# A change to a kernel

A Trainium2 kernel in raw Bass. Each change is traced through the code before it is run; then its result is given, and at the end why.

## The inputs

From the reference program:

~~~python
kernel_name = 'mk_rec_standalone_d1_rec_r8_d56f49'
~~~

The reference program's inputs, by name, type and shape:

~~~text
r_feature_vals: float32 [1024, 39]
r_feature_ids: int32 [1024, 39]
L0_rec_emb: float32 [125000, 16]
L0_rec_bias_emb: float32 [125000, 1]
L0_rec_cin_W0: float32 [200, 1521]
L0_rec_cin_b0: float32 [200]
L0_rec_cin_W1: float32 [200, 3900]
L0_rec_cin_b1: float32 [200]
L0_rec_cin_W2: float32 [200, 3900]
L0_rec_cin_b2: float32 [200]
L0_rec_dnn_W0: float32 [400, 624]
L0_rec_dnn_b0: float32 [400]
L0_rec_dnn_W1: float32 [400, 400]
L0_rec_dnn_b1: float32 [400]
L0_rec_fc_W: float32 [1, 800]
L0_rec_fc_b: float32 [1]
~~~

## The kernel

This version passes the check below.

~~~python
from contextlib import ExitStack
import concourse.bass as bass
from concourse import mybir
P = 128
BATCH = 1024
FIELDS = 39
DIM = 16
VOCAB = 125000
EMB_COLS = DIM + 1
OUTS = 200
HID = 100
DNN = 400
TILES = BATCH // P
CHUNKS = TILES * DIM
SHIFTS = FIELDS // 2 + 1
PAIRS = SHIFTS * FIELDS
X_ROW = FIELDS + SHIFTS - 1
K_LAYER = [PAIRS, HID * FIELDS, HID * FIELDS]
KT = [-(-(k + 1) // P) for k in K_LAYER]
KT_ALL = sum(KT)
COL0 = [P * sum(KT[:n]) for n in range(3)]
QUARTER = 32
H_QUARTER = HID // 4
Q_COLS = QUARTER * KT[1]
GROUP = 4
GROUPS = [-(-k // GROUP) for k in KT]
RING = 4
PIECES = [1, 4, 4]
HSPLIT = [-(-(2 * GROUP * QUARTER * j) // FIELDS) for j in range(4)] + [H_QUARTER]
WHOLE = [None, 6, 3]
assert 4 * Q_COLS == P * KT[1] == P * KT[2] and H_QUARTER * FIELDS < Q_COLS
DENSE_K = [FIELDS * DIM, DNN]
ROWS = [[P] * k for k in KT] + [[min(P, k - t) for t in range(0, k, P)] for k in DENSE_K]
SIZE = [GROUP, GROUP, GROUP, 2, GROUP]
GROUPS += [-(-len(ROWS[job]) // SIZE[job]) for job in (3, 4)]
FIRST, SECOND = 3, 4
DKT = len(ROWS[FIRST]) + len(ROWS[SECOND])
STAGE = 1000
STAGES = 8
F32 = mybir.dt.float32
F32R = mybir.dt.float32r
I32 = mybir.dt.int32
ALU = mybir.AluOpType
ACT = mybir.ActivationFunctionType
AX_X = mybir.AxisListType.X
SPLIT_GROUPS = [GROUPS[0], GROUPS[1] - 1, GROUPS[2] - 1]
STEP = sum(SPLIT_GROUPS)
LAST = CHUNKS - 1
DENSE_STEP = GROUPS[FIRST] + GROUPS[SECOND]
CIN_GROUPS = STEP * CHUNKS
assert STEP % RING == 0 and DENSE_STEP % RING == 0
def first_group(i):
    return 2 * SPLIT_GROUPS[0] + SPLIT_GROUPS[1] + STEP * (i - 1)
def dense_group(i):
    return CIN_GROUPS + GROUPS[FIRST] + DENSE_STEP * (i - 1)
SLOT = first_group(1) % RING
DENSE_SLOT = dense_group(1) % RING
def groups_of(job, c):
    return [(job, c, q) for q in range(GROUPS[job])]
def whole(job, q):
    return job in (1, 2) and q == WHOLE[job]
def splits_in(groups):
    return sum(1 for job, c, q in groups if not whole(job, q))
def step_groups(i):
    l0, l1 = groups_of(0, i + 1), groups_of(1, i)
    return l0[:1] + l1[:3] + l0[1:] + l1[3:] + groups_of(2, i - 1)
L0_DONE = 4
L1_DONE = 9
def dense_groups(i):
    return groups_of(FIRST, i) + groups_of(SECOND, i - 1)
def group_tiles(job, q):
    return range(SIZE[job] * q, min(SIZE[job] * (q + 1), len(ROWS[job])))
def group_parts(job, q):
    parts = []
    for t in group_tiles(job, q):
        at = (t % SIZE[job]) * P
        if parts and parts[-1][0] == ROWS[job][t]:
            parts[-1] = (parts[-1][0], slice(parts[-1][1].start, at + P))
        else:
            parts.append((ROWS[job][t], slice(at, at + P)))
    return parts
def weights_at(layer, t):
    before = sum(KT[n] - (GROUP if WHOLE[n] is not None else 0) for n in range(layer))
    skipped = WHOLE[layer] is not None and t >= GROUP * (WHOLE[layer] + 1)
    return (before + t - (GROUP if skipped else 0)) * 2 * OUTS
def start_groups():
    return groups_of(0, 0) + groups_of(0, 1) + groups_of(1, 0)
def is_first(c):
    return isinstance(c, int) and c == 0
def tail_groups():
    return groups_of(1, LAST) + groups_of(2, LAST - 1) + groups_of(2, LAST) + groups_of(FIRST, 0) + dense_groups(1)
def rec_kernel(nc, x_store, vals, ids, table, w0_ab, w0_ba, w1, w2, d0, d0_b, d1, d1_b, fc_w, fc_b, out):
    with ExitStack() as ctx:
        def sb(name, shape, dt):
            return ctx.enter_context(nc.sbuf_tensor(name, shape, dt))
        def sem(name):
            return ctx.enter_context(nc.semaphore(name))
        W = sb("W", [P, weights_at(2, KT[2])], F32R)
        w_whole = sb("w_whole", [P, 2, GROUP, OUTS], F32)
        x_whole = sb("x_whole", [P, 2, GROUP * P], F32)
        prods = sb("prods", [P, KT_ALL * P], F32)
        xhi = sb("xhi", [P, RING, GROUP * P], F32R)
        xlo = sb("xlo", [P, RING, GROUP * P], F32R)
        xin = sb("xin", [P, 2 * DIM * X_ROW], F32)
        xq = sb("xq", [P, 2, 4, DIM * FIELDS], F32)
        raw = sb("raw", [P, FIELDS * EMB_COLS], F32)
        val = sb("val", [P, TILES * FIELDS], F32)
        idi = sb("idi", [P, TILES * FIELDS], I32)
        idf = sb("idf", [P, TILES * FIELDS], F32)
        neg = sb("neg", [P, TILES * FIELDS], F32)
        idx = sb("idx", [P, FIELDS], I32)
        fbias = sb("fbias", [P, TILES * FIELDS], F32)
        ident = sb("ident", [P, P], F32)
        fcw = sb("fcw", [P, 2 * OUTS + DNN], F32)
        fcb = sb("fcb", [P, 1], F32)
        acc_lo = sb("acc_lo", [P, 3, OUTS], F32)
        acc_sum = sb("acc_sum", [P, 3, OUTS], F32)
        hq = [sb("h1q", [P, 4, H_QUARTER], F32), sb("h2q", [P, 4, H_QUARTER], F32)]
        spent = sb("spent", [P, 3, OUTS], F32)
        part = sb("part", [P, 3 * CHUNKS], F32)
        dense_part = sb("dense_part", [P, TILES], F32)
        sums = sb("sums", [P, 4 * TILES], F32)
        total = sb("total", [P, 3 * TILES], F32)
        score = sb("score", [P, TILES], F32)
        n0, n1 = len(ROWS[FIRST]) * DNN, len(ROWS[SECOND]) * DNN
        raw_d0 = prods[:, 0:n0].rearrange("p (k o) -> p k o", o=DNN)
        raw_d1 = prods[:, n0:n0 + n1].rearrange("p (k o) -> p k o", o=DNN)
        dense_bias = prods[:, n0 + n1:n0 + n1 + 2 * DNN]
        dense_w = W[:, 0:DKT * 2 * DNN].rearrange("p (k two o) -> p k two o", two=2, o=DNN)
        assert n0 + n1 + 2 * DNN <= COL0[2] and DKT * 2 * DNN <= weights_at(2, 0)
        dense_x = raw[:, 0:DENSE_K[0]]
        at = COL0[2]
        dense_sum = [prods[:, at:at + DNN], prods[:, at + DNN:at + 2 * DNN]]
        dense_h = prods[:, at + 2 * DNN:at + 3 * DNN]
        dense_spent = prods[:, at + 3 * DNN:at + 4 * DNN]
        def quartered_products(layer):
            return prods[:, COL0[layer]:COL0[layer] + 4 * Q_COLS].rearrange("p (q c) -> p q c", q=4)
        turn = [ctx.enter_context(nc.psum_tensor(f"turn{r}", [P, GROUP * P], F32)) for r in range(RING)]
        acc = [ctx.enter_context(nc.psum_tensor(f"acc{n}", [P, 512], F32)) for n in range(3)]
        s_small = sem("small_loaded")
        s_wwhole = sem("whole_weights_loaded")
        s_fc = sem("fc_loaded")
        s_stage = [sem(f"staged{n}") for n in range(STAGES)]
        s_wsum = sem("w0_summed")
        s_whi = sem("weights_high")
        s_wlo = sem("weights_low")
        s_pad = sem("pads_set")
        s_ident = sem("ident_set")
        s_ids = sem("ids_step")
        s_mark = sem("pool_waited")
        s_idx = sem("idx_copied")
        s_gather = sem("rows_gathered")
        s_xfirst = sem("first_inputs_scaled")
        s_xin = sem("inputs_scaled")
        s_xstore = sem("inputs_stored")
        s_xq = sem("inputs_quartered")
        s_prod = [sem(f"products{n}") for n in range(3)]
        s_turn = [sem(f"turned{n}") for n in range(5)]
        s_xhi = sem("x_high")
        s_xlo = sem("x_low")
        s_mm = sem("split_group_multiplied")
        s_mmw = [None, sem("whole_group1_multiplied"), sem("whole_group2_multiplied")]
        s_acclo = [sem(f"acc_low_copied{n}") for n in range(3)]
        s_acc = [sem(f"acc_summed{n}") for n in range(5)]
        s_hq = [sem("h1_quartered"), sem("h2_quartered")]
        s_dot = [sem(f"fc_dotted{n}") for n in range(3)]
        s_draw = sem("dense_raw_loaded")
        s_dwhi = sem("dense_weights_high")
        s_dwlo = sem("dense_weights_low")
        s_dx = sem("dense_x_copied")
        s_dh = sem("dense_hidden")
        s_ddot = sem("dense_dotted")
        s_fin = sem("final_step")
        s_out = sem("output_stored")
        block = ctx.enter_context(nc.Block())
        per = STAGE // OUTS
        pieces = []
        for layer, src in ((0, w0_ab), (1, w1), (2, w2)):
            for t0, t1 in ([(0, KT[0])] if layer == 0 else
                           [(0, GROUP * WHOLE[layer]), (GROUP * (WHOLE[layer] + 1), KT[layer])]):
                for t in range(t0, t1, per):
                    n = min(per, t1 - t)
                    pieces.append((src, t, weights_at(layer, t), n, "first" if layer == 0 else "whole"))
                    if layer == 0:
                        pieces.append((w0_ba, t, weights_at(layer, t), n, "second"))
        splits = [i for i, p in enumerate(pieces) if p[4] != "first"]
        def staged(i):
            return prods[:, STAGE * (i % STAGES):STAGE * (i % STAGES) + pieces[i][3] * OUTS]
        def splits_before_reuse(i):
            old = i - STAGES + (pieces[i - STAGES][4] == "first")
            return sum(1 for k in splits if k <= old)
        def split_source(i):
            return staged(i - 1 if pieces[i][4] == "second" else i).rearrange("p (k o) -> p k o", o=OUTS)
        def weight_half(i, half):
            _, _, at, n, _ = pieces[i]
            return W[:, at:at + n * 2 * OUTS].rearrange("p (k two o) -> p k two o", two=2, o=OUTS)[:, :, half, :]
        @block.sync
        def _(sp):
            sp.dma_start(idi[:], ids.rearrange("(p t) m -> p (t m)", p=P)).then_inc(s_small, 16)
            sp.dma_start(val[:], vals.rearrange("(p t) m -> p (t m)", p=P)).then_inc(s_small, 16)
            for i, (src, t, at, n, kind) in enumerate(pieces):
                if i >= STAGES:
                    sp.wait_ge(s_wlo, splits_before_reuse(i))
                sp.dma_start(staged(i).rearrange("p (k o) -> p k o", k=n),
                             src[:, t:t + n, :]).then_inc(s_stage[i % STAGES], 16)
            for n, src in ((1, w1), (2, w2)):
                sp.dma_start(w_whole[:, n - 1, :, :],
                             src[:, GROUP * WHOLE[n]:GROUP * (WHOLE[n] + 1), :]).then_inc(s_wwhole, 16)
            sp.dma_start(fcw[:], fc_w.partition_broadcast(P)).then_inc(s_fc, 16)
            sp.dma_start(fcb[:], fc_b.partition_broadcast(P)).then_inc(s_fc, 16)
            def quarter_inputs(tile, reuse):
                sp.wait_ge(s_xin, 3 * tile + 3)
                if reuse:
                    sp.wait_ge(s_prod[2], (tile - 1) * (PIECES[2] * DIM))
                sp.dma_start(x_store[bass.ds(tile * P, P), :].rearrange("p (d m) -> p d m", m=FIELDS),
                             xin[:, bass.ds((tile % 2) * (DIM * X_ROW), DIM * X_ROW)].rearrange(
                                 "p (d x) -> p d x", x=X_ROW)[:, :, 0:FIELDS]).then_inc(s_xstore, 16)
                sp.wait_ge(s_xstore, 16 * tile + 16)
                for i in range(4):
                    sp.dma_start(xq[QUARTER * i:QUARTER * (i + 1), bass.ds(tile % 2, 1), :, :].squeeze(1),
                                 x_store[bass.ds(tile * P, P), :].rearrange(
                                     "(q s) x -> s q x", q=4)).then_inc(s_xq, 16)
            sp.wait_ge(s_xfirst, 2)
            quarter_inputs(0, False)
            quarter_inputs(1, False)
            with sp.Fori(2, TILES) as tile:
                quarter_inputs(tile, True)
            sp.wait_ge(s_turn[0], GROUPS[0] * CHUNKS)
            sp.wait_ge(s_turn[1], GROUPS[1] * CHUNKS)
            sp.dma_start(raw_d0, d0).then_inc(s_draw, 16)
            sp.dma_start(raw_d1, d1).then_inc(s_draw, 16)
            sp.dma_start(dense_bias[:, 0:DNN], d0_b.partition_broadcast(P)).then_inc(s_draw, 16)
            sp.dma_start(dense_bias[:, DNN:2 * DNN], d1_b.partition_broadcast(P)).then_inc(s_draw, 16)
            def load_dense(tile):
                sp.dma_start(dense_x, x_store[bass.ds(tile * P, P), :]).then_inc(s_dx, 16)
            sp.wait_ge(s_gather, 16 * (FIELDS * TILES + sum(
                1 for m in range(FIELDS) if m * (DIM - 1) // FIELDS < 3)))
            load_dense(0)
            with sp.Fori(1, TILES) as tile:
                sp.wait_ge(s_turn[FIRST], GROUPS[FIRST] * tile)
                load_dense(tile)
            sp.wait_ge(s_fin, 6)
            sp.dma_start(out.rearrange("(p t) -> p t", p=P), score[:]).then_inc(s_out, 16)
            sp.wait_ge(s_out, 16)
        @block.gpsimd
        def _(pool):
            def waited():
                pool.sem_inc(s_mark, 1)
            def copy_idx(tile, nth):
                nc.gpsimd.tensor_copy(idx[:], idi[:, bass.ds(tile * FIELDS, FIELDS)]).then_inc(s_idx, 1)
                pool.wait_ge(s_idx, nth)
                waited()
            def gather(m):
                nc.gpsimd.indirect_dma_start(
                    out=raw[:, m * EMB_COLS:(m + 1) * EMB_COLS], out_offset=None, in_=table,
                    in_offset=bass.IndirectOffsetOnAxis(ap=idx[:, m:m + 1], axis=0)).then_inc(s_gather, 16)
            def scale_chunks(tile, first, end, done):
                rows = raw[:].rearrange("p (m d) -> p d m", d=EMB_COLS)
                v = val[:, bass.ds(tile * FIELDS, FIELDS)]
                x = xin[:, bass.ds((tile % 2) * (DIM * X_ROW), DIM * X_ROW)].rearrange("p (d x) -> p d x", x=X_ROW)
                more, n = X_ROW - FIELDS, end - first
                nc.gpsimd.tensor_tensor(x[:, first:end, 0:FIELDS], rows[:, first:end, :],
                                        v.unsqueeze(1).broadcast_to([P, n, FIELDS]), ALU.mult).then_inc(done, 1)
                nc.gpsimd.tensor_tensor(x[:, first:end, FIELDS:X_ROW], rows[:, first:end, 0:more],
                                        v[:, 0:more].unsqueeze(1).broadcast_to([P, n, more]),
                                        ALU.mult).then_inc(done, 1)
            def scale(tile, first=0):
                pool.wait_ge(s_gather, tile * (16 * FIELDS) + 16 * FIELDS)
                waited()
                scale_chunks(tile, first, DIM, s_xin)
                rows = raw[:].rearrange("p (m d) -> p d m", d=EMB_COLS)
                nc.gpsimd.tensor_tensor(fbias[:, bass.ds(tile * FIELDS, FIELDS)], rows[:, DIM, :],
                                        val[:, bass.ds(tile * FIELDS, FIELDS)], ALU.mult).then_inc(s_xin, 1)
                pool.wait_ge(s_xin, 3 * tile + 3)
                waited()
            def product0(c, tile, d, reuse):
                if reuse:
                    pool.wait_ge(s_turn[0], GROUPS[0] * c)
                    waited()
                x = xin[:, bass.ds((tile % 2) * (DIM * X_ROW) + d * X_ROW, X_ROW)]
                wrapped = bass.AP(tensor=x.tensor, offset=x.offset, ap=[list(x.ap[0]), [1, SHIFTS], [1, FIELDS]])
                nc.gpsimd.tensor_tensor(
                    prods[:, 0:PAIRS].rearrange("p (s a) -> p s a", a=FIELDS),
                    x[:, 0:FIELDS].unsqueeze(1).broadcast_to([P, SHIFTS, FIELDS]), wrapped,
                    ALU.mult).then_inc(s_prod[0], 1)
            def product(layer, c, tile, d, reuse):
                pool.wait_ge(s_hq[layer - 1], 4 * c + 4)
                waited()
                out = quartered_products(layer)
                x = xq[:].rearrange("p t q x -> p (t q) x")
                x = x[:, bass.ds((tile % 2) * 4, 4), bass.ds(d * FIELDS, FIELDS)]
                for j in range(PIECES[layer]):
                    a, b = HSPLIT[j], HSPLIT[j + 1]
                    if reuse:
                        last = min(2 * j + 3, GROUPS[layer])
                        pool.wait_ge(s_turn[layer], GROUPS[layer] * (c - 1) + last)
                        waited()
                    nc.gpsimd.tensor_tensor(
                        out[:, :, a * FIELDS:b * FIELDS].rearrange("p q (h m) -> p q h m", m=FIELDS),
                        hq[layer - 1][:, :, a:b].unsqueeze(3).broadcast_to([P, 4, b - a, FIELDS]),
                        x.unsqueeze(2).broadcast_to([P, 4, b - a, FIELDS]), ALU.mult).then_inc(s_prod[layer], 1)
            def step(k, m):
                def chunk(m):
                    return k * DIM + m, k + m // DIM, m % DIM
                product0(*chunk(m + 1), True)
                product(1, *chunk(m), True)
                product(2, *chunk(m - 1), True)
            SCALE_AT = 12
            def gathers(j):
                for m in range(FIELDS):
                    if m * (DIM - 1) // FIELDS == (j - SCALE_AT - 1) % DIM:
                        gather(m)
            nc.gpsimd.memset(ident[:], 0.0).then_inc(s_ident, 1)
            pool.wait_ge(s_ident, 1)
            nc.gpsimd.affine_select(out=ident[:], in_=ident[:], compare_op=ALU.not_equal, fill=1.0, base=0,
                                    pattern=[[-1, P]], channel_multiplier=1).then_inc(s_ident, 1)
            pool.wait_ge(s_ids, 4)
            copy_idx(0, 1)
            for m in range(FIELDS):
                gather(m)
            pool.wait_ge(s_small, 32)
            pool.wait_ge(s_gather, 16 * FIELDS)
            scale_chunks(0, 0, 1, s_xfirst)
            pool.wait_ge(s_xfirst, 2)
            pool.wait_ge(s_pad, 1)
            product0(0, 0, 0, False)
            scale(0, first=1)
            product0(1, 0, 1, True)
            copy_idx(1, 2)
            for j in range(SCALE_AT + 1, DIM):
                gathers(j)
            pool.wait_ge(s_xq, 64)
            product(1, 0, 0, 0, False)
            product0(2, 0, 2, True)
            product(1, 1, 0, 1, True)
            product(2, 0, 0, 0, False)
            with pool.Fori(0, TILES - 1) as k:
                for j in range(DIM):
                    gathers(j)
                    if j == SCALE_AT:
                        pool.wait_ge(s_xq, 64 * k + 64)
                        scale(k + 1)
                        copy_idx((k + 2) % TILES, k + 3)
                    if j == 14:
                        pool.wait_ge(s_xq, 64 * k + 128)
                    step(k, j + 2)
            with pool.Fori(2, DIM - 1) as d:
                t = TILES - 1
                product0(d + (t * DIM + 1), t, d + 1, True)
                product(1, d + t * DIM, t, d, True)
                product(2, d + (t * DIM - 1), t, d - 1, True)
            product(1, LAST, TILES - 1, DIM - 1, True)
            product(2, LAST - 1, TILES - 1, DIM - 2, True)
            product(2, LAST, TILES - 1, DIM - 1, True)
        @block.tensor
        def _(pe):
            def turn_group(n, slot, job, c, q):
                if not (isinstance(n, int) and n < RING):
                    pe.wait_ge(s_xlo, n - (RING - 1))
                if job == 0:
                    pe.wait_ge(s_prod[0], c + 1)
                elif job == FIRST:
                    pe.wait_ge(s_dx, 16 * c + 16)
                else:
                    pe.wait_ge(s_dh, c + 1)
                src = prods if job == 0 else dense_x if job == FIRST else dense_h
                for t in group_tiles(job, q):
                    rows, at = ROWS[job][t], (t % SIZE[job]) * P
                    mm = pe.transpose(turn[slot][0:rows, at:at + P], src[:, t * P:t * P + rows], ident[:])
                mm.then_inc(s_turn[job], 1)
            def multiply_group(n, slot, job, c, q):
                if whole(job, q):
                    pe.wait_ge(s_turn[job], GROUPS[job] * c + (q + 1))
                else:
                    pe.wait_ge(s_xlo, n + 1)
                bank = acc[job] if job < 3 else acc[job - 3]
                first, last = q == 0, q == GROUPS[job] - 1
                if first and not is_first(c):
                    pe.wait_ge(s_acc[job], c)
                elif first and job >= 3:
                    pe.wait_ge(s_acc[job - 3], CHUNKS)
                    pe.wait_ge(s_dwlo, 2)
                tiles = group_tiles(job, q)
                for t in tiles:
                    start, end = first and t == tiles[0], last and t == tiles[-1]
                    rows, at = ROWS[job][t], (t % SIZE[job]) * P
                    if whole(job, q):
                        mm = pe.matmul(bank[:, 0:OUTS], x_whole[:, job - 1, at:at + P],
                                       w_whole[:, job - 1, t % GROUP, :], start=False, stop=False,
                                       skip_group_check=True)
                        continue
                    hi, lo = xhi[0:rows, slot, at:at + P], xlo[0:rows, slot, at:at + P]
                    if job < 3:
                        w = W[:, weights_at(job, t):weights_at(job, t) + 2 * OUTS]
                        pe.matmul(bank[:, 0:2 * OUTS], hi, w, start=start, stop=end, skip_group_check=True)
                        mm = pe.matmul(bank[:, 0:OUTS], lo, w[:, 0:OUTS], start=False, stop=end,
                                       skip_group_check=True)
                    else:
                        k = t if job == FIRST else len(ROWS[FIRST]) + t
                        whi, wlo = dense_w[0:rows, k, 0, :], dense_w[0:rows, k, 1, :]
                        pe.matmul(bank[:, 0:DNN], hi, whi, start=start, stop=False)
                        pe.matmul(bank[:, 0:DNN], hi, wlo, start=False, stop=False)
                        mm = pe.matmul(bank[:, 0:DNN], lo, whi, start=False, stop=end)
                mm.then_inc(s_mmw[job] if whole(job, q) else s_mm, 1)
            def run(n0, slot0, groups, ahead, fresh=False, distance=2):
                following = groups + ahead
                def turn_ahead(g):
                    if g < len(following) and following[g][0] not in (1, 2):
                        before = splits_in(following[:g])
                        turn_group(n0 + before, (slot0 + before) % RING, *following[g])
                if fresh:
                    for g in range(2):
                        turn_ahead(g)
                for g in range(len(groups)):
                    turn_ahead(g + distance)
                    before = splits_in(groups[:g])
                    multiply_group(n0 + before, (slot0 + before) % RING, *groups[g])
            pe.wait_ge(s_ident, 2)
            pe.wait_ge(s_pad, 1)
            pe.wait_ge(s_wwhole, 32)
            run(0, 0, start_groups(), step_groups(1)[:2], fresh=True)
            run(first_group(1), SLOT, step_groups(1), step_groups(2)[:3], distance=3)
            with pe.Fori(2, LAST - 1) as i:
                run(first_group(i), SLOT, step_groups(i), step_groups(i + 1)[:3], distance=3)
            run(first_group(LAST - 1), SLOT, step_groups(LAST - 1), tail_groups()[:3], distance=3)
            run(first_group(LAST), SLOT, tail_groups(), dense_groups(2)[:3], distance=3)
            with pe.Fori(2, TILES - 1) as i:
                run(dense_group(i), DENSE_SLOT, dense_groups(i), dense_groups(i + 1)[:3], distance=3)
            run(dense_group(TILES - 1), DENSE_SLOT, dense_groups(TILES - 1), [], distance=3)
            run(dense_group(TILES), DENSE_SLOT, groups_of(SECOND, TILES - 1), [], fresh=True)
        @block.scalar
        def _(act):
            for s, i in enumerate(splits):
                if pieces[i][4] == "second":
                    act.wait_ge(s_wsum, s + 1)
                else:
                    act.wait_ge(s_stage[i % STAGES], 16 * (i // STAGES + 1))
                nc.scalar.activation(weight_half(i, 0), split_source(i), ACT.Copy).then_inc(s_whi, 1)
            def high(n, slot, job, c, q):
                act.wait_ge(s_turn[job], GROUPS[job] * c + (q + 1))
                if not (isinstance(n, int) and n < RING):
                    act.wait_ge(s_mm, n - (RING - 1))
                for rows, cols in group_parts(job, q):
                    op = nc.scalar.activation(xhi[0:rows, slot, cols], turn[slot][0:rows, cols], ACT.Copy)
                op.then_inc(s_xhi, 1)
            def low_copy(layer, c, n_last):
                act.wait_ge(s_mm, n_last + 1)
                if not is_first(c):
                    act.wait_ge(s_acc[layer], c)
                nc.scalar.activation(acc_lo[:, layer, :], acc[layer][:, OUTS:2 * OUTS],
                                     ACT.Copy).then_inc(s_acclo[layer], 1)
            def quarter(layer, c, i):
                act.wait_ge(s_acc[layer], c + 1)
                if not is_first(c):
                    act.wait_ge(s_prod[layer + 1], PIECES[layer + 1] * c)
                for q in range(4):
                    op = nc.scalar.activation(
                        hq[layer][QUARTER * i:QUARTER * (i + 1), q, :],
                        acc_sum[QUARTER * q:QUARTER * (q + 1), layer, H_QUARTER * i:H_QUARTER * (i + 1)], ACT.Relu)
                op.then_inc(s_hq[layer], 1)
            def dense_relu(tile):
                act.wait_ge(s_acc[FIRST], tile + 1)
                if not is_first(tile):
                    act.wait_ge(s_turn[SECOND], tile)
                nc.scalar.activation(dense_h, dense_sum[0], ACT.Relu).then_inc(s_dh, 1)
            def dense_split(n, src, k0):
                act.wait_ge(s_draw, 64)
                act.wait_ge(s_mm, first_group(LAST) + SPLIT_GROUPS[1])
                nc.scalar.activation(dense_w[:, k0:k0 + n, 0, :], src, ACT.Copy).then_inc(s_dwhi, 1)
            def run(n0, slot0, groups, then):
                for g in range(len(groups)):
                    if not whole(groups[g][0], groups[g][2]):
                        before = splits_in(groups[:g])
                        high(n0 + before, (slot0 + before) % RING, *groups[g])
                    for what in then.get(g, ()):
                        what()
            run(0, 0, start_groups(), {
                1: [lambda: low_copy(0, 0, 1)] + [lambda i=i: quarter(0, 0, i) for i in range(4)],
                5: [lambda: low_copy(0, 1, 3)],
                7: [lambda i=i: quarter(0, 1, i) for i in range(4)]})
            def step(i, n, second=False):
                groups = step_groups(i)
                then = {g: [] for g in range(len(groups))}
                if second:
                    then[1] += [lambda: low_copy(1, i - 1, n - 1)]
                    then[2] += [lambda k=k: quarter(1, i - 1, k) for k in range(4)]
                else:
                    then[2] += [lambda: low_copy(2, i - 2, n - 1)]
                then[L0_DONE + 3] += [lambda: low_copy(0, i + 1, n + splits_in(groups[:L0_DONE]))]
                for k in range(4):
                    then[L0_DONE + 4 + k // 1] += [lambda k=k: quarter(0, i + 1, k)]
                    then[L1_DONE + 5 + k // 1] += [lambda k=k: quarter(1, i, k)]
                then[L1_DONE + 3] += [lambda: low_copy(1, i, n + splits_in(groups[:L1_DONE]))]
                run(n, SLOT, groups, then)
            step(1, first_group(1), second=True)
            with act.Fori(2, LAST - 1) as i:
                step(i, first_group(i))
            step(LAST - 1, first_group(LAST - 1))
            n = first_group(LAST)
            tail = tail_groups()
            def last_number(g):
                return n + splits_in(tail[:g])
            run(n, SLOT, tail, {
                1: [lambda: low_copy(2, LAST - 2, n - 1)],
                9: [lambda: low_copy(1, LAST, last_number(7))],
                10: [lambda: quarter(1, LAST, 0), lambda: quarter(1, LAST, 1)],
                11: [lambda: quarter(1, LAST, 2), lambda: quarter(1, LAST, 3)],
                17: [lambda: low_copy(2, LAST - 1, last_number(15))],
                18: [lambda: dense_split(len(ROWS[FIRST]), raw_d0, 0)],
                20: [lambda: dense_split(len(ROWS[SECOND]), raw_d1, len(ROWS[FIRST]))],
                25: [lambda: low_copy(2, LAST, last_number(23))],
                28: [lambda: dense_relu(0)]})
            with act.Fori(2, TILES - 1) as i:
                run(dense_group(i), DENSE_SLOT, dense_groups(i), {0: [lambda: dense_relu(i - 1)]})
            run(dense_group(TILES - 1), DENSE_SLOT, dense_groups(TILES - 1), {0: [lambda: dense_relu(TILES - 2)]})
            dense_relu(TILES - 1)
            run(dense_group(TILES), DENSE_SLOT, groups_of(SECOND, TILES - 1), {})
        @block.vector
        def _(dve):
            dve.wait_ge(s_small, 32)
            nc.vector.tensor_copy(idf[:], idi[:]).then_inc(s_ids, 1)
            dve.wait_ge(s_ids, 1)
            nc.vector.tensor_scalar(neg[:], idf[:], 0.0, float(VOCAB), ALU.is_lt, ALU.mult).then_inc(s_ids, 1)
            dve.wait_ge(s_ids, 2)
            nc.vector.tensor_tensor(idf[:], idf[:], neg[:], ALU.add).then_inc(s_ids, 1)
            dve.wait_ge(s_ids, 3)
            nc.vector.tensor_scalar(idi[:], idf[:], 0.0, float(VOCAB - 1), ALU.max, ALU.min).then_inc(s_ids, 1)
            for s, i in enumerate(splits):
                if pieces[i][4] == "second":
                    for k in (i - 1, i):
                        dve.wait_ge(s_stage[k % STAGES], 16 * (k // STAGES + 1))
                    nc.vector.tensor_tensor(staged(i - 1), staged(i - 1), staged(i), ALU.add).then_inc(s_wsum, 1)
                dve.wait_ge(s_whi, s + 1)
                nc.vector.tensor_tensor(weight_half(i, 1), split_source(i), weight_half(i, 0).bitcast(F32),
                                        ALU.subtract).then_inc(s_wlo, 1)
            dve.wait_ge(s_wlo, len(splits))
            for layer in range(3):
                if layer == 0:
                    nc.vector.memset(prods[:, PAIRS:PAIRS + 1], 1.0)
                    nc.vector.memset(prods[:, PAIRS + 1:KT[0] * P], 0.0)
                else:
                    pad, one = quartered_products(layer), H_QUARTER * FIELDS
                    nc.vector.memset(pad[:, :, one:one + 1], 1.0)
                    last = nc.vector.memset(pad[:, :, one + 1:Q_COLS], 0.0)
            last.then_inc(s_pad, 1)
            dve.wait_ge(s_fc, 32)
            def turn_group(n, slot, layer, c, q):
                dve.wait_ge(s_prod[layer], PIECES[layer] * c + (q // 2 + 1))
                tiles = len(group_tiles(layer, q))
                if whole(layer, q):
                    if not is_first(c):
                        dve.wait_ge(s_mmw[layer], c)
                    place = x_whole[:, layer - 1, 0:tiles * P]
                else:
                    dve.wait_ge(s_xlo, n - (RING - 1))
                    place = turn[slot][:, 0:tiles * P]
                at = group_tiles(layer, q)[0] * QUARTER
                src = quartered_products(layer)[:, :, at:at + tiles * QUARTER]
                nc.vector.transpose(place.rearrange("p (t q s) -> p t q s", q=4, s=QUARTER),
                                    src.rearrange("p q (t k) -> p t q k", k=QUARTER)).then_inc(s_turn[layer], 1)
            def low(n, slot, job, c, q):
                dve.wait_ge(s_xhi, n + 1)
                for rows, cols in group_parts(job, q):
                    op = nc.vector.tensor_tensor(xlo[0:rows, slot, cols], turn[slot][0:rows, cols],
                                                 xhi[0:rows, slot, cols].bitcast(F32), ALU.subtract)
                op.then_inc(s_xlo, 1)
            def add(layer, c):
                dve.wait_ge(s_acclo[layer], c + 1)
                if not is_first(c):
                    dve.wait_ge(s_dot[layer], c)
                    if layer < 2:
                        dve.wait_ge(s_hq[layer], 4 * c)
                nc.vector.tensor_tensor(acc_sum[:, layer, :], acc[layer][:, 0:OUTS], acc_lo[:, layer, :],
                                        ALU.add).then_inc(s_acc[layer], 1)
            def dot(layer, c):
                o, f, n = ((HID, 0, HID), (HID, HID, HID), (0, 2 * HID, OUTS))[layer]
                dve.wait_ge(s_acc[layer], c + 1)
                nc.vector.scalar_tensor_tensor(
                    out=spent[:, layer, 0:n], in0=acc_sum[:, layer, o:o + n], scalar=0.0, in1=fcw[:, f:f + n],
                    op0=ALU.max, op1=ALU.mult,
                    accum_out=part[:, bass.ds(c + layer * CHUNKS, 1)]).then_inc(s_dot[layer], 1)
            def dense_add(layer, tile):
                last = dense_group(tile) + 2 if layer == 0 else dense_group(tile + 1) + 3
                if layer == 0 and is_first(tile):
                    last = CIN_GROUPS + 2
                dve.wait_ge(s_mm, last + 1)
                if not is_first(tile):
                    if layer == 0:
                        dve.wait_ge(s_dh, tile)
                    else:
                        dve.wait_ge(s_ddot, tile)
                nc.vector.tensor_tensor(dense_sum[layer], acc[layer][:, 0:DNN],
                                        dense_bias[:, layer * DNN:(layer + 1) * DNN],
                                        ALU.add).then_inc(s_acc[FIRST + layer], 1)
            def dense_dot(tile):
                dve.wait_ge(s_acc[SECOND], tile + 1)
                nc.vector.scalar_tensor_tensor(
                    out=dense_spent, in0=dense_sum[1], scalar=0.0, in1=fcw[:, 2 * OUTS:2 * OUTS + DNN],
                    op0=ALU.max, op1=ALU.mult,
                    accum_out=dense_part[:, bass.ds(tile, 1)]).then_inc(s_ddot, 1)
            def dense_split(s, n, src, k0):
                dve.wait_ge(s_dwhi, s + 1)
                nc.vector.tensor_tensor(dense_w[:, k0:k0 + n, 1, :], src, dense_w[:, k0:k0 + n, 0, :].bitcast(F32),
                                        ALU.subtract).then_inc(s_dwlo, 1)
            def run(n0, slot0, groups, then, ahead=()):
                following = groups + list(ahead)
                for g in range(len(groups)):
                    if g + 2 < len(following) and following[g + 2][0] in (1, 2):
                        before = splits_in(following[:g + 2])
                        turn_group(n0 + before, (slot0 + before) % RING, *following[g + 2])
                    if not whole(groups[g][0], groups[g][2]):
                        before = splits_in(groups[:g])
                        low(n0 + before, (slot0 + before) % RING, *groups[g])
                    for what in then.get(g, ()):
                        what()
            run(0, 0, start_groups(), {
                1: [lambda: add(0, 0), lambda: dot(0, 0)],
                5: [lambda: add(0, 1), lambda: dot(0, 1)]}, step_groups(1)[:2])
            def step(i, n, second=False, last=False):
                ahead = tail_groups()[:2] if last else step_groups(i + 1)[:2]
                run(n, SLOT, step_groups(i), {
                    1 if second else 2: [(lambda: add(1, i - 1)) if second else (lambda: add(2, i - 2))],
                    2 if second else 3: [(lambda: dot(1, i - 1)) if second else (lambda: dot(2, i - 2))],
                    L0_DONE + 3: [lambda: add(0, i + 1)],
                    L0_DONE + 4: [lambda: dot(0, i + 1)],
                    L1_DONE + 3: [lambda: add(1, i)],
                    L1_DONE + 4: [lambda: dot(1, i)]}, ahead)
            step(1, first_group(1), second=True)
            with dve.Fori(2, LAST - 1) as i:
                step(i, first_group(i))
            step(LAST - 1, first_group(LAST - 1), last=True)
            run(first_group(LAST), SLOT, tail_groups(), {
                1: [lambda: add(2, LAST - 2)],
                2: [lambda: dot(2, LAST - 2)],
                9: [lambda: add(1, LAST)],
                10: [lambda: dot(1, LAST)],
                17: [lambda: add(2, LAST - 1)],
                18: [lambda: dot(2, LAST - 1), lambda: dense_split(0, len(ROWS[FIRST]), raw_d0, 0)],
                20: [lambda: dense_split(1, len(ROWS[SECOND]), raw_d1, len(ROWS[FIRST]))],
                25: [lambda: add(2, LAST)],
                26: [lambda: dot(2, LAST)],
                28: [lambda: dense_add(0, 0)]})
            def dense_step(i):
                run(dense_group(i), DENSE_SLOT, dense_groups(i), {
                    0: [lambda: dense_add(0, i - 1)],
                    1: [lambda: dense_add(1, i - 2), lambda: dense_dot(i - 2)]})
            with dve.Fori(2, TILES - 1) as i:
                dense_step(i)
            dense_step(TILES - 1)
            dense_add(0, TILES - 1)
            dense_add(1, TILES - 2)
            dense_dot(TILES - 2)
            run(dense_group(TILES), DENSE_SLOT, groups_of(SECOND, TILES - 1), {})
            n = dense_group(TILES)
            dve.wait_ge(s_mm, n + 1)
            dve.wait_ge(s_ddot, TILES - 1)
            nc.vector.tensor_tensor(dense_sum[1], acc[1][:, 0:DNN], dense_bias[:, DNN:2 * DNN],
                                    ALU.add).then_inc(s_acc[SECOND], 1)
            dense_dot(TILES - 1)
            for layer in range(3):
                dve.wait_ge(s_dot[layer], CHUNKS)
            dve.wait_ge(s_xin, 3 * TILES)
            nc.vector.tensor_reduce(sums[:, 0:3 * TILES], part[:].rearrange("p (n d) -> p n d", d=DIM),
                                    AX_X, ALU.add).then_inc(s_fin, 1)
            nc.vector.tensor_reduce(sums[:, 3 * TILES:4 * TILES], fbias[:].rearrange("p (t m) -> p t m", m=FIELDS),
                                    AX_X, ALU.add).then_inc(s_fin, 1)
            dve.wait_ge(s_fin, 2)
            T = TILES
            nc.vector.tensor_tensor(total[:, 0:T], sums[:, 0:T], sums[:, T:2 * T], ALU.add).then_inc(s_fin, 1)
            nc.vector.tensor_tensor(total[:, T:2 * T], sums[:, 2 * T:3 * T], sums[:, 3 * T:4 * T],
                                    ALU.add).then_inc(s_fin, 1)
            dve.wait_ge(s_fin, 4)
            nc.vector.tensor_tensor(total[:, 2 * T:3 * T], total[:, 0:T], total[:, T:2 * T], ALU.add).then_inc(s_fin, 1)
            dve.wait_ge(s_fin, 5)
            dve.wait_ge(s_ddot, TILES)
            nc.vector.scalar_tensor_tensor(out=score[:], in0=total[:, 2 * T:3 * T], scalar=fcb[:, 0:1],
                                           in1=dense_part[:], op0=ALU.add, op1=ALU.add).then_inc(s_fin, 1)
def kernel(**inputs):
    import numpy as np
    import concourse.bacc as bacc
    from concourse.bass_utils import run_bass_kernel_spmd
    a = {k: np.asarray(v) for k, v in inputs.items()}
    def rows_to_tiles(rows, tiles):
        full = np.zeros((tiles * P, rows.shape[1]), np.float32)
        full[:rows.shape[0]] = rows
        return np.ascontiguousarray(full.reshape(tiles, P, -1).transpose(1, 0, 2))
    w0 = a["L0_rec_cin_W0"]
    field = np.arange(FIELDS)
    left = np.tile(field, SHIFTS)
    right = (left + np.repeat(np.arange(SHIFTS), FIELDS)) % FIELDS
    ab = np.concatenate([w0[:, left * FIELDS + right].T, a["L0_rec_cin_b0"][None]])
    ba = np.zeros((PAIRS, OUTS), np.float32)
    ba[FIELDS:] = w0[:, right[FIELDS:] * FIELDS + left[FIELDS:]].T
    def quartered_rows(n):
        used = H_QUARTER * FIELDS
        full = np.zeros((4, Q_COLS, OUTS), np.float32)
        full[:, :used] = a[f"L0_rec_cin_W{n}"].T.reshape(4, used, OUTS)
        full[0, used] = a[f"L0_rec_cin_b{n}"]
        return np.ascontiguousarray(
            full.reshape(4, KT[n], QUARTER, OUTS).transpose(0, 2, 1, 3).reshape(P, KT[n], OUTS))
    d0 = a["L0_rec_dnn_W0"].reshape(DNN, FIELDS, DIM).transpose(2, 1, 0).reshape(DIM * FIELDS, DNN)
    arrays = {
        "vals": a["r_feature_vals"],
        "ids": a["r_feature_ids"],
        "table": np.concatenate([a["L0_rec_emb"], a["L0_rec_bias_emb"]], axis=1),
        "w0_ab": rows_to_tiles(ab, KT[0]),
        "w0_ba": rows_to_tiles(ba, KT[0]),
        "w1": quartered_rows(1),
        "w2": quartered_rows(2),
        "d0": rows_to_tiles(d0, len(ROWS[FIRST])),
        "d0_b": a["L0_rec_dnn_b0"],
        "d1": rows_to_tiles(a["L0_rec_dnn_W1"].T, len(ROWS[SECOND])),
        "d1_b": a["L0_rec_dnn_b1"],
        "fc_w": a["L0_rec_fc_W"].reshape(-1),
        "fc_b": a["L0_rec_fc_b"],
    }
    nc = bacc.Bacc("TRN2", target_bir_lowering=False, num_devices=1)
    args = [nc.dram_tensor(n, v.shape, mybir.dt.from_np(v.dtype), kind="ExternalInput").ap()
            for n, v in arrays.items()]
    args.append(nc.dram_tensor("scores", (BATCH,), F32, kind="ExternalOutput").ap())
    x_store = nc.dram_tensor("x_store", (BATCH, DIM * FIELDS), F32, kind="Internal").ap()
    rec_kernel(nc, x_store, *args)
    r = run_bass_kernel_spmd(nc, [{n: np.ascontiguousarray(v) for n, v in arrays.items()}], core_ids=[0])
    return r.results[0]["scores"]
~~~

## The check

Each version is built for the chip and then run in the instruction-level simulator with its race detector on. The run must end, and the outputs must be finite and agree with the reference within bounds. A version can fail by a data race, a semaphore race, a deadlock, NaN or inf, wrong values, a read of memory that it has not written, or a refusal by the build. The simulator fills memory that was never written with NaN and refuses most reads of bytes that still belong to an earlier tile. The race detector takes semaphore waits and drains, with what follows from them, as order. Queue order serves between TensorE's matmuls and transposes, except in the row-tile case below; on another engine it does not order a compute instruction's write after an earlier compute instruction's read, whatever the distance. It also counts as data races, when nothing orders them, two engines on one PSUM bank and 32-partition quadrant, reads included; two matmuls from different row tiles of one tiling mode into one bank and quadrant; and two Pool instructions in which different Q7 cores both read or both write the same 16 partitions, the cores being counted from each operand's start partition. A wait on an engine's compute instruction covers its earlier compute instructions. Most reads of SBUF or PSUM bytes last written under another tensor's name are refused, padding included.

## Change 1, to the kernel above

~~~diff
--- before.py
+++ after.py
@@ -114,7 +114,6 @@
         fcw = sb("fcw", [P, 2 * OUTS + DNN], F32)
         fcb = sb("fcb", [P, 1], F32)
         acc_lo = sb("acc_lo", [P, 3, OUTS], F32)
-        acc_sum = sb("acc_sum", [P, 3, OUTS], F32)
         hq = [sb("h1q", [P, 4, H_QUARTER], F32), sb("h2q", [P, 4, H_QUARTER], F32)]
         spent = sb("spent", [P, 3, OUTS], F32)
         part = sb("part", [P, 3 * CHUNKS], F32)
@@ -376,9 +375,15 @@
                 bank = acc[job] if job < 3 else acc[job - 3]
                 first, last = q == 0, q == GROUPS[job] - 1
                 if first and not is_first(c):
-                    pe.wait_ge(s_acc[job], c)
+                    if job >= 3:
+                        pe.wait_ge(s_acc[job], c)
+                    else:
+                        pe.wait_ge(s_dot[job], c)
+                        if job < 2:
+                            pe.wait_ge(s_hq[job], 4 * c)
                 elif first and job >= 3:
-                    pe.wait_ge(s_acc[job - 3], CHUNKS)
+                    pe.wait_ge(s_dot[job - 3], CHUNKS)
+                    pe.wait_ge(s_hq[job - 3], 4 * CHUNKS)
                     pe.wait_ge(s_dwlo, 2)
                 tiles = group_tiles(job, q)
                 for t in tiles:
@@ -456,7 +461,7 @@
                 for q in range(4):
                     op = nc.scalar.activation(
                         hq[layer][QUARTER * i:QUARTER * (i + 1), q, :],
-                        acc_sum[QUARTER * q:QUARTER * (q + 1), layer, H_QUARTER * i:H_QUARTER * (i + 1)], ACT.Relu)
+                        acc[layer][QUARTER * q:QUARTER * (q + 1), H_QUARTER * i:H_QUARTER * (i + 1)], ACT.Relu)
                 op.then_inc(s_hq[layer], 1)
             def dense_relu(tile):
                 act.wait_ge(s_acc[FIRST], tile + 1)
@@ -566,17 +571,13 @@
                 op.then_inc(s_xlo, 1)
             def add(layer, c):
                 dve.wait_ge(s_acclo[layer], c + 1)
-                if not is_first(c):
-                    dve.wait_ge(s_dot[layer], c)
-                    if layer < 2:
-                        dve.wait_ge(s_hq[layer], 4 * c)
-                nc.vector.tensor_tensor(acc_sum[:, layer, :], acc[layer][:, 0:OUTS], acc_lo[:, layer, :],
+                nc.vector.tensor_tensor(acc[layer][:, 0:OUTS], acc[layer][:, 0:OUTS], acc_lo[:, layer, :],
                                         ALU.add).then_inc(s_acc[layer], 1)
             def dot(layer, c):
                 o, f, n = ((HID, 0, HID), (HID, HID, HID), (0, 2 * HID, OUTS))[layer]
                 dve.wait_ge(s_acc[layer], c + 1)
                 nc.vector.scalar_tensor_tensor(
-                    out=spent[:, layer, 0:n], in0=acc_sum[:, layer, o:o + n], scalar=0.0, in1=fcw[:, f:f + n],
+                    out=spent[:, layer, 0:n], in0=acc[layer][:, o:o + n], scalar=0.0, in1=fcw[:, f:f + n],
                     op0=ALU.max, op1=ALU.mult,
                     accum_out=part[:, bass.ds(c + layer * CHUNKS, 1)]).then_inc(s_dot[layer], 1)
             def dense_add(layer, tile):
~~~

### Trace

1. The diff, hunk by hunk.
- Hunk 1 removes the SBUF tensor `acc_sum`.
- Hunk 2, `multiply_group` on TensorE: the first group of a chunk c > 0 of jobs 0 to 2 waits on `s_dot[job] >= c`, and for jobs 0 and 1 on `s_hq[job] >= 4*c`, in place of `s_acc[job] >= c`. The first dense tile waits on `s_dot[job-3] >= CHUNKS` and `s_hq[job-3] >= 4*CHUNKS`.
- Hunk 3, `quarter` on ScalarE reads the PSUM tensor `acc[layer]`, partitions 32q..32q+31, columns 25i..25i+24.
- Hunk 4, `add` on VectorE loses its waits on `s_dot` and `s_hq` and writes in place into `acc[layer][:, 0:200]`; `dot` reads `acc[layer][:, o:o+n]` from PSUM.

2. Geometry and operands. Each `acc[n]` is [128, 512] fp32, 2048 bytes per partition, one bank. `add` writes fp32 to PSUM, a 4-byte dtype. It names `acc` as output and as in0, and `acc_lo` in SBUF as in1, so only one tensor input comes from PSUM. `dot` has in0 in PSUM, `fcw` in SBUF and an immediate scalar. `quarter` reads PSUM from starts 0, 32, 64, 96 and writes `hq` from 32i; the same shift between input and output existed with the SBUF source, and no operand rule for PSUM reads is broken by fp32 at element alignment. All bytes read, columns 0..199, are written under the name `acc` by the matmuls and then by `add`. The operands are legal as printed.

3. Does the VectorE write spoil the next accumulation? The first matmul of a chunk is `pe.matmul(bank[:, 0:2 * OUTS], hi, w, start=start, ...)` with `start = first and t == tiles[0]`. It clears the bits of the bank on all four quadrants and overwrites columns 0..399. The dense first matmul does likewise over `0:DNN`. The summed values left by `add` are overwritten, not added to.

4. Do the removed waits in `add` leave a gap? They guarded `acc_sum` against the previous chunk's `dot` and `quarter`. Now `add(layer, c)` waits `s_acclo[layer] >= c+1`; `low_copy` waits `s_mm >= n_last+1`; that last group follows the chunk's first group on TensorE, which waited `s_dot >= c` and `s_hq >= 4c`. The chain covers the old readers. `low_copy` reads the bank on ScalarE and `add` touches it only after `s_acclo`, so these two are ordered.

5. Do the TensorE waits cover all users before the overwrite? For layer 0, chunk 1: `s_dot[0] >= 1` implies `s_acc[0] >= 1` through the wait in `dot`, and `s_hq[0] >= 4` means four `quarter` calls finished, one increment each on the last activation. Layer 2 has no `quarter`, so `s_dot[2] >= c` suffices. At the end `s_hq[0]` and `s_hq[1]` reach 4·128 = 512 and `s_dot` reaches 128, so the dense waits can be met. The overwrite side is closed.

6. Are `quarter` and `dot` ordered against each other? First trip, layer 0, chunk 0. K_LAYER[0] = 780, KT[0] = 7, GROUPS[0] = 2, so chunk 0 ends at g = 1 of `start_groups()`.
- ScalarE after g = 1: `low_copy(0, 0, 1)`, then `quarter(0, 0, i)` for i = 0..3. Each has only `act.wait_ge(s_acc[layer], c + 1)`, that is `s_acc[0] >= 1`, since `is_first(0)` skips the `s_prod` wait.
- VectorE after g = 1: `add(0, 0)`, then `dot(0, 0)` with `dve.wait_ge(s_acc[layer], c + 1)`, also `s_acc[0] >= 1`.
One increment, from `add(0, 0)`, releases both engines. `dot(0, 0)` has (o, f, n) = (100, 0, 100) and reads `acc[0][:, 100:200]`, all four quadrants. `quarter(0, 0, 0)` reads `acc[0][0:32, 0:25]`, then quadrants 1, 2, 3 of the same bank.

7. Does any earlier wait close step 6? ScalarE never waits on `s_dot`. Its earlier waits, `s_mm >= 2` and `s_turn[0]`, precede `add(0, 0)` and cannot include the later `dot`. VectorE between `add` and `dot` waits only on `s_acc[0]`; the `s_hq` wait that stood in `add` concerned the previous chunk and is gone. Neither read precedes the other. The columns are disjoint, 0..99 against 100..199, but the Trainium skill, page "PSUM — Partial Sum Buffer", states that ScalarE and VectorE on one bank and quadrant collide even as two readers at different columns. The check counts this pairing as a data race. With `acc_sum` in SBUF the two reads were harmless; in PSUM they are not.

8. The race recurs. In `step(i)`, `dot(0, i+1)` sits after g = 8 on VectorE and `quarter(0, i+1, 0)` after g = 8 on ScalarE. `quarter` follows `high` of g = 8, whose waits reach at most the VectorE transpose of group 8, issued at VectorE's g = 6, before `dot`. `dot` follows `low` of g = 8, which waits for `high` of g = 8, issued before `quarter`. The pair is again unordered on `acc[0]`. Layer 1 has the same shape at g = 13 and 14.

9. Can a deadlock come before step 6? The path to the race needs TensorE g = 0 and 1 of chunk 0, where `is_first(c)` and job < 3 add no wait. `turn_ahead(2)` and `turn_ahead(3)` come before those multiplies finish and wait `s_prod[0] >= 2`; Pool's `product0(1, 0, 1, True)` waits only `s_turn[0] >= 2` and `s_xin >= 3`. These are met. The new wait at g = 2, `s_hq[0] >= 4` and `s_dot[0] >= 1`, depends on ScalarE and VectorE work placed after their g = 1; VectorE's `turn_group` looks ahead to g = 3, job 0, so nothing blocks. The race is reached first.

10. Later deadlock, briefly. Step i has 18 groups: 0 is layer 0, 1..3 layer 1, 4 layer 0, 5..9 layer 1, 10..17 layer 2. `quarter(1, i, k)` runs after g = 14..17, and TensorE needs `s_hq[1] >= 4(i+1)` at g = 1 of the next step; ScalarE's g = 17 needs only VectorE transposes and `s_mm` of earlier groups. `quarter(0, i+1, k)` at g = 8..11 precedes the next g = 0. `dot(2, i-2)` at g = 3 precedes g = 10. In step 1, TensorE g = 1 waits `s_hq[1] >= 4` and `s_dot[1] >= 1`, produced after g = 2 on ScalarE and VectorE. `high` of g = 2 is split number 13 and waits `s_mm >= 10`, met before step 1 (first_group(1) = 11); `low` of g = 2 follows the transpose of g = 3, number 14, `s_xlo >= 11`. These waits show no cycle.

11. Weighing. The operands, the accumulation and the TensorE waits close. The certain fault is the unordered ScalarE and VectorE reads of bank `acc[0]` at chunk 0, absent from the semaphore order on every schedule and met before any later wait could hang. The forecast is a data race, a PSUM bank conflict between `quarter(0, 0, 0)` and `dot(0, 0)`.

Verdict before the run: it fails with a data race (chance of passing: 2 in 100).

### Result

The version failed with a data race.

~~~text
PsumBankConflict: PSUM bank conflict (core 0): Activation READ(acc0) and the earlier DVE READ(acc0) both use PSUM bank 4, partitions 0-31, and nothing orders them: the earlier instruction is DVE instruction #30 and engine Activation is only synchronized with DVE instructions through #29.
Prior Instruction I-3625 : DVE TensorScalarPtr wait:S[acc_summed0]>=1 out=[dt.float32@spent_set:[[600, 128], [1, 100]], dt.float32@part_set:[[384, 128], [1, 1]]] in=[dt.float32@acc0_set+100:[[512, 128], [1, 100]], 0, dt.float32@fcw_set:[[800, 128], [1, 100]]] op0=AluOpType.max reverse0=False op1=AluOpType.mult reverse1=False apply_transpose=False is_tensor_scalar_addr=False is_scalar_tensor_tensor=True is_tensor_tensor_scan=False negate_second_output=False  update:S[fc_dotted0]++1
Current Instruction I-2875 : ACT Activation wait:S[acc_summed0]>=1 out=[dt.float32@h1q_set:[[100, 32], [1, 25]]] in=[dt.float32@acc0_set:[[512, 32], [1, 25]], 0, 1, 0] func=ActivationFunctionType.Relu 
~~~

## Trying a fix

Step 6 found this: I-3625, `dot(0, 0)`, is DVE #30; I-2875, `quarter(0, 0, 0)`, follows only #29, `add(0, 0)`. Both read bank 4, partitions 0-31. Step 8 names later pairs in `step(i)`. `quarter` must wait for `s_dot[layer]`, which already implies `s_acc[layer]`.

~~~diff
--- before.py
+++ after.py
@@ -456,5 +456,5 @@
                                      ACT.Copy).then_inc(s_acclo[layer], 1)
             def quarter(layer, c, i):
-                act.wait_ge(s_acc[layer], c + 1)
+                act.wait_ge(s_dot[layer], c + 1)
                 if not is_first(c):
                     act.wait_ge(s_prod[layer + 1], PIECES[layer + 1] * c)
~~~

Every `quarter` of both layers now follows its `dot`, and through it `add`. The risk is a deadlock. In each step `dot(0, i+1)` needs only `high` of g = 8, issued before `quarter`; `dot(1, i)` sits at g = 13, before g = 14. Start, step 1 and tail keep the same order, and the Pool products needed come from earlier quarters. TensorE's waits still cover both readers. A hidden second fault is the remaining doubt. Chance of passing: 91 in 100.

The patched version passed the check.

The run confirms that one wait in `quarter` cures the fault and keeps the sums in PSUM; the patched version was not run on a chip. It gives up the overlap of `dot` with `quarter` of the same chunk. "must wait" is too strong: `dot`, moved behind the quarters, could wait instead. "needs only `high` of g = 8" is false: g = 8 has q = 6 = `WHOLE[1]`, so it has no `high`, and `turn_group` for g = 10 also precedes `dot`.

## Why change 1 failed

The deciding rule is in the Trainium skill, "PSUM — Partial Sum Buffer": two engines may not use one bank and quadrant at once, even as readers of disjoint columns. By that page a chip is harmed too when the reads overlap: a collision error and mostly wrong read data (not run on a chip). Before the change both reads went to `acc_sum` in SBUF, where unordered reads by these two engines do not conflict.

The trace in hindsight. The forecast was right, and steps 6 and 7 decided it.

Step 8 is false in "`quarter` follows `high` of g = 8" and "`dot` follows `low` of g = 8". Groups 5..9 are layer 1 with q = 3..7, so g = 8 has q = 6 = `WHOLE[1]` and issues neither; the last `high` and `low` are at g = 7. In the failing version the pair stays unordered by the code, since `add(0, i + 1)` after g = 7 releases both (not run). The wait in the patched version orders this repeat too.

The failing run settles steps 2 and 9: the build accepted the operands and no hang came first. The patched version keeps the in-place sum and the new TensorE waits of steps 3 to 5, and it passed. It also ran to the end with the waits of step 10, and with the later wait that `quarter` now has, so they form no cycle.

To carry over. When a change moves a result from SBUF into a PSUM bank, list every engine that reads or writes that bank and check that each pair of accesses by two engines to one quadrant of it is ordered by waits or drains, directly or through a chain. Two readers on different engines released by the same increment are unordered unless something else orders them, and disjoint columns do not help.
